# A change to a kernel

A Trainium2 kernel in raw Bass. Each change is traced through the code before it is run; then its result is given, and at the end why.

## The inputs

The reference program's inputs, by name, type and shape:

~~~text
L0_attn_x: float32 [4, 256, 256]
L0_attn_Wq: float32 [256, 256]
L0_attn_Wkv_down: float32 [64, 256]
L0_attn_Wk_up: float32 [256, 64]
L0_attn_Wv_up: float32 [256, 64]
L0_attn_Wo: float32 [256, 256]
L0_ffn_w_fc: float32 [1024, 256]
L0_ffn_w_proj: float32 [256, 1024]
~~~

## The kernel

This version passes the check below. Parts that the changes do not touch are left out, as marked.

~~~python
import concourse.bass as bass
from concourse import mybir
from contextlib import ExitStack
B, T, C, L, H, F = 4, 256, 256, 64, 16, 1024
HD = C // H
P = 128
WINDOW, SINK = 64, 4
TT_ = T // P
CC = C // P
FC = F // P
G = 4
NT = H // G
BLK = 64
VW = HD + 1
QB = 128.0
# ... lines 16 to 23 stand in the diff
    bf16, fp16 = mybir.dt.bfloat16, mybir.dt.float16
    ALU = mybir.AluOpType
# ... lines 26 to 28 left out
    with ctx:
        def sb(name, shape, dt):
            return ctx.enter_context(nc.sbuf_tensor(name, shape, dt))
        def sem(name):
            return ctx.enter_context(nc.semaphore(name))
# ... lines 34 to 37 left out
        mask1 = sb("mask1", [P, T - BLK], bf16)
        msink = sb("msink", [P, H * SINK], bf16)
        bias = sb("bias", [BIAS_ROWS, 2 * H + 1, P], bf16)
        mov = sb("mov", [BIAS_ROWS, T], bf16)
        rowlo = sb("rowlo", [P, 1], fp32)
# ... lines 43 to 49 stand in the diff
        wvu_r = sb("wvu_r", [P, CC, L], fp32)
# ... lines 51 to 78 stand in the diff
        ve1 = sb("ve1", [P, TT_], fp32)
        rs1 = sb("rs1", [P, TT_], fp32)
# ... lines 81 to 86 left out
        gx = sb("gx", [P, TT_], fp32)
        gxr = sb("gxr", [P, TT_], fp32)
# ... lines 89 to 99 stand in the diff
        KL = sb("KL", [P, NT, T], fp16)
        BDH = sb("BDH", [P, NT, P], fp16)
        BDL = sb("BDL", [P, NT, P], fp16)
        VH = sb("VH", [P, 3, H, VW], fp16)
        VL = sb("VL", [P, 3, H, VW], fp16)
        vs32 = sb("vs32", [H * SINK, H, HD], fp32)
        VSH = sb("VSH", [H * SINK, H, VW], fp16)
# ... lines 107 to 112 left out
        EH = sb("EH", [P, G, NT, T], fp16)
        EL = sb("EL", [P, G, NT, T], fp16)
        ES32 = sb("ES32", [H * SINK, T], fp32)
        ESH = sb("ESH", [H * SINK, T], fp16)
# ... lines 117 to 123 stand in the diff
        gl = sb("gl", [P, TT_, F], fp32)
        sth = sb("sth", [P, TT_, 2, 6], fp32)
# ... lines 126 to 137 left out
        ring = [ctx.enter_context(nc.psum_tensor(f"ring{i}", [P, 2, 512], fp32)) for i in range(3)]
        aux = ctx.enter_context(nc.psum_tensor("aux", [P, 512], fp32))
        acc = ctx.enter_context(nc.psum_tensor("acc", [P, 512], fp32))
        def stage(name, per):
            return sem(name), per, 0
        primed = []
        def primed_stage(name, per):
            primed.append(sem(name))
            return primed[-1], per, 1
        ld_id = sem("ld_id"); ld_const = sem("ld_const"); ld_w = [sem(f"ld_w{n}") for n in ("q", "kv", "ku", "vu", "o")]; ld_wf = sem("ld_wf"); ld_wp = sem("ld_wp")
        ld_x = stage("ld_x", 16); ld_res = stage("ld_res", 16); st_out = primed_stage("st_out", 16)
        memsets = sem("memsets")
# ... lines 150 to 162 stand in the diff
        gx_ok = stage("gx_ok", TT_); tx_ok = stage("tx_ok", TT_); a1_ok = stage("a1_ok", 1)
        pool_f = stage("pool_f", 4)
        s1 = stage("s1", 6); s1s = stage("s1s", 1); red1 = primed_stage("red1", 6); red1s = stage("red1s", 1)
# ... lines 166 to 172 stand in the diff
        xa_ok = primed_stage("xa_ok", TT_); o_ok = primed_stage("o_ok", TT_)
        DF, DB = 9, 11
        dve_f = stage("dve_f", DF); dve_b = stage("dve_b", DB)
        def wait(eng, st, b, k=None):
            s, per, start = st
            v = b * per + (per if k is None else k) + start
            if not isinstance(v, int) or v > start:
                eng.wait_ge(s, v)
        def wait_before(eng, st, b):
            wait(eng, st, b, 0)
# ... lines 183 to 187 left out
        out_v = out.rearrange("b (i p) c -> b p i c", p=P)
        USES = (
# ... lines 190 to 196 stand in the diff
        NU = len(USES)
        assert NU % 3 == 0
        AT = {(n, i): u for u, (n, i, _) in enumerate(USES)}
        def take(eng, name, i, b, back, front):
            u = AT[(name, i)]
# ... lines 202 to 232 left out
        def _(sp):
# ... lines 234 to 237 left out
            for dst, src in ((rowlo, c_rowlo), (gmask, c_gmask), (vsmask, c_vsmask), (idh, c_idh), (VSH, c_vsones),
# ... lines 239 to 241 left out
                sp.dma_start(view, src).then_inc(ld_const, 16)
            def body(b, back, front):
# ... lines 244 to 246 left out
                if back:
                    wait_before(sp, xa_ok, b)
                    sp.dma_start(xres[:], x_v[b]).then_inc(ld_res[0], 16)
# ... lines 250 to 254 left out
        def _(pool):
            for n, (dst, v) in enumerate(((neghalf, -0.5), (wsq, 0.0), (ones, 1.0), (BDH, 0.0), (BDL, 0.0),
                                          (VH, 1.0), (VL, 0.0), (VSL, 0.0))):
                nc.gpsimd.memset(dst[:], v).then_inc(memsets, 1)
            pool.wait_ge(memsets, N_SET)
# ... lines 260 to 268 stand in the diff
                wait(pool, exh, b, r + 1)
                if r == 0:
                    wait_before(pool, pv, b)
                at = (slice(None), slice(2 * gp, 2 * gp + 2), slice(2 * tp, 2 * tp + 2))
                nc.gpsimd.tensor_tensor(EL[at].rearrange("p g t q -> p g (t q)"), E32[:, r % 2],
                                        EH[at].rearrange("p g t q -> p g (t q)"), ALU.subtract).then_inc(el_ok[0], 1)
            def body(b, back, front):
                if front:
                    f = b + 1
                    wait_apart(pool, var1, f)
                    nc.gpsimd.tensor_scalar(ve1[:], mv1[:, :, 1], LN_EPS, None, ALU.add).then_inc(pool_f[0], 1)
                    wait(pool, pool_f, f, 1)
                    nc.gpsimd.tensor_tensor(rs1[:], ve1[:], neghalf[:, 0:TT_], ALU.pow).then_inc(rstd1[0], 1)
# ... lines 282 to 284 left out
                if front:
                    wait_apart(pool, gx_ok, f)
                    nc.gpsimd.tensor_scalar(ve2[:], mv2[:, :, 1], FFN_EPS, None, ALU.add).then_inc(pool_f[0], 1)
                    wait(pool, pool_f, f, 2)
                    nc.gpsimd.tensor_tensor(rs2[:], ve2[:], neghalf[:, 0:TT_], ALU.pow).then_inc(pool_f[0], 1)
                    wait(pool, pool_f, f, 3)
                    nc.gpsimd.tensor_tensor(ga1[:], rs2[:], gx[:], ALU.mult).then_inc(pool_f[0], 1)
# ... lines 292 to 296 left out
                    nc.gpsimd.tensor_scalar(a1[:], ga1[:], gam128[:, 0:1], None, ALU.mult).then_inc(a1_ok[0], 1)
                if back:
# ... lines 299 to 301 left out
                    nc.gpsimd.tensor_tensor(ESL[:], ES32[:], ESH[:], ALU.subtract).then_inc(els[0], 1)
                    for i in range(TT_):
                        wait_apart(pool, gh_ok, b, i + 1)
                        nc.gpsimd.tensor_scalar(veh[:, i:i + 1], mvh[:, i, 1:2], FFN_EPS, None, ALU.add).then_inc(pool_b[0], 1)
                        wait(pool, pool_b, b, 3 * i + 1)
                        nc.gpsimd.tensor_tensor(rsh[:, i:i + 1], veh[:, i:i + 1], neghalf[:, 0:1], ALU.pow).then_inc(pool_b[0], 1)
                        wait(pool, pool_b, b, 3 * i + 2)
                        nc.gpsimd.tensor_tensor(ga2[:, i:i + 1], rsh[:, i:i + 1], gh[:, i:i + 1], ALU.mult).then_inc(pool_b[0], 1)
# ... lines 310 to 312 left out
                        nc.gpsimd.tensor_scalar(a2[:, i:i + 1], ga2[:, i:i + 1], gam128[:, 1:2], None, ALU.mult).then_inc(a2_ok[0], 1)
            schedule(pool, body)
        @block.scalar
        def _(act):
            for n, (dst, src) in enumerate(((wq_r[:], wq.rearrange("(c p) k -> p c k", p=P)), (wkv_r[:], wkv),
                                            (wku_r[:], wku.rearrange("(c p) k -> p c k", p=P)),
# ... lines 319 to 325 stand in the diff
                rows = w.shape[0]
# ... lines 327 to 345 stand in the diff
                    for i in range(TT_):
                        wait(act, fc, b, i + 1)
# ... lines 348 to 350 left out
                        nc.scalar.activation(gl[:, i, :], ring[AT[("fc", i)] % 3][:].rearrange("p a n -> p (a n)"),
                                             ACT.Gelu, scale=a1[:, i:i + 1]).then_inc(gelu[0], 1)
                    for r in range(4):
# ... lines 354 to 358 left out
                        src = ring[AT[("p2", r)] % 3]
# ... lines 360 to 363 left out
                        nc.scalar.activation(E32[:, r % 2], src[:], ACT.Exp, scale=un[:, 0:1]).then_inc(ex[0], 1)
                        nc.scalar.activation(EH[at].rearrange("p g t q -> p g (t q)"), src[:], ACT.Exp, scale=un[:, 0:1]).then_inc(exh[0], 1)
                    wait(act, s2s, b)
                    for e in (ES32, ESH):
                        nc.scalar.activation(e[:], aux[0:H * SINK, 0:T], ACT.Exp, scale=un[0:H * SINK, 0:1]).then_inc(exs[0], 1)
# ... lines 369 to 371 left out
                if front:
                    wait(act, tr_x, f)
# ... lines 374 to 380 stand in the diff
                    if not back:
                        weights()
# ... lines 383 to 391 stand in the diff
                    nc.scalar.activation(qh[:], ring[AT[("f_q", 0)] % 3][:].rearrange("p a n -> p (a n)"), ACT.Copy).then_inc(qh_ok[0], 1)
                    wait(act, mm_k, f)
# ... lines 394 to 400 stand in the diff
                    else:
# ... lines 402 to 408 stand in the diff
                    for i in range(TT_):
                        wait(act, tr_h, b, i + 1)
                        if i == 0:
                            wait_before(act, pr, b)
                        nc.scalar.activation(t2h[:, i].rearrange("p k n -> p (k n)"), ring[AT[("t2T", i)] % 3][:].rearrange("p a n -> p (a n)"),
# ... lines 414 to 420 stand in the diff
                    nc.scalar.activation(tern[:, 1, c * C:(c + 1) * C], wpr_r[:, c // 4, (c % 4) * C:(c % 4 + 1) * C], ACT.Abs,
                                         accum_out=wsum[:, 1, c:c + 1]).then_inc(w_abs, 1)
            def weights_transposed():
                for c in range(CC):
                    act.wait_ge(w_tr, 4 + c)
                    nc.scalar.activation(fcT[:, c, :], ring[1 + c][:, 0, :].bitcast(fp16), ACT.Copy).then_inc(w_ev, 1)
            schedule(act, body)
        @block.vector
        def _(dve):
            def flat(t):
                return t.rearrange("p a n -> p (a n)")
            pro = [0]
            def did_pro(ins):
                pro[0] += 1
                ins.then_inc(dve_pro, 1)
            def settle_pro():
# ... lines 437 to 453 stand in the diff
                                        apply_absolute_value=True).then_inc(w_abs, 1)
            def weights():
                dve.wait_ge(w_tot, 1)
                did_pro(nc.vector.tensor_reduce(out=gam[:], in_=acc[:, 0:2 * FC].rearrange("p (a c) -> p a c", a=2), axis=AX.X, op=ALU.add))
                settle_pro()
                nc.vector.tensor_scalar(gam128[:], gam[:], 1.0 / (F * C * QB), None, ALU.mult).then_inc(means, 1)
# ... lines 460 to 464 left out
            def ternary(n):
# ... lines 466 to 468 left out
                nc.vector.scalar_tensor_tensor(out=tern[:, n], in0=w, scalar=thr[:, n:n + 1], in1=neg_t[:, n],
                                               op0=ALU.is_gt, op1=ALU.subtract).then_inc(w_tern, 1)
            def second_transposed():
                for j, slot in enumerate((acc, aux)):
                    dve.wait_ge(w_tr, 6 + j)
                    nc.vector.tensor_copy(prT[:, 4 * j:4 * j + 4, :], slot[:].bitcast(fp16).rearrange("p (k c) -> p k c", k=4)).then_inc(w_ev, 1)
            def body(b, back, front):
# ... lines 476 to 482 left out
                if back:
                    for r in range(6):
                        wait(dve, s1, b, r + 1)
                        src = ring[AT[("p1", r)] % 3]
# ... lines 487 to 502 left out
                    nc.vector.tensor_scalar(mhl[:, :, 0, :], mm[:], -1.0, None, ALU.mult).then_inc(m_ok[0], 1)
                    wait(dve, m_ok, b, 1)
                    nc.vector.scalar_tensor_tensor(out=mhl[:, :, 1, :], in0=mm[:], scalar=-1.0, in1=mhl[:, :, 0, :],
                                                   op0=ALU.mult, op1=ALU.subtract).then_inc(m_ok[0], 1)
                    wait(dve, mT, b)
                    wait_before(dve, s2s, b)
                    nc.vector.tensor_copy(mov[BLK:BLK + 2 * H, :], aux[BLK:BLK + 2 * H, 0:T // 2].bitcast(bf16)).then_inc(mT_ok[0], 1)
                if front:
# ... lines 511 to 520 left out
                    if back:
                        wait(dve, tr_x, b)
                    for i in range(TT_):
                        nc.vector.tensor_scalar(xn[:, i, :], xin[:, i, :], mv1[:, i, 0:1], rs1[:, i:i + 1],
                                                ALU.subtract, ALU.mult).then_inc(xn_ok[0], 1)
# ... lines 526 to 541 left out
                    did(nc.vector.reciprocal(gxr[:], gx[:]), "f")
                    settle("f")
# ... lines 544 to 549 stand in the diff
                        wait(dve, gelu, b, i + 1)
                        for j in range(2):
                            did(nc.vector.bn_stats(sth[:, i, j, :], gl[:, i, 512 * j:512 * j + 512]), "b")
                        settle("b", wait_apart)
                        did(nc.vector.bn_aggr(mvh[:, i, :], flat(sth[:, i])), "b")
                        settle("b")
                        nc.vector.tensor_scalar(nmh[:, i:i + 1], mvh[:, i, 0:1], -1.0, None, ALU.mult).then_inc(nm_ok[0], 1)
                    for i in range(TT_):
# ... lines 558 to 561 left out
                                                apply_absolute_value=True).then_inc(gh_ok[0], 1)
                        wait(dve, gh_ok, b, i + 1)
# ... lines 564 to 569 stand in the diff
                        o = (acc if i == 0 else aux)[:, 0:H * VW].rearrange("p (h d) -> p h d", h=H)
                        did(nc.vector.reciprocal(rden[:, i, :], o[:, :, HD]), "b")
# ... lines 572 to 585 stand in the diff
                    wait(dve, qh_ok, f)
                    if not back:
                        dve.wait_ge(ld_const, N_CONST)
                        dve.wait_ge(memsets, N_SET)
                    nc.vector.scalar_tensor_tensor(out=flat(Q), in0=qh[:], scalar=rowlo[:, 0:1],
# ... lines 591 to 598 stand in the diff
                        o = bass.AP(o.tensor, o.offset, [o.ap[0], [P + SINK, NT], [NT * SINK, G], [1, SINK]])
# ... lines 600 to 610 stand in the diff
                    nc.vector.tensor_tensor(VSL[:, :, 0:HD], vs32[:], VSH[:, :, 0:HD], ALU.subtract).then_inc(vs_ok[0], 1)
# ... lines 612 to 614 left out
                if back:
                    for i in range(TT_):
# ... lines 617 to 626 stand in the diff
                        wait(dve, pr, b, i + 1)
                        wait(dve, a2_ok, b, i + 1)
                        nc.vector.scalar_tensor_tensor(out=ob[:, i, :], in0=acc[:, i * C:(i + 1) * C], scalar=a2[:, i:i + 1],
                                                       in1=xat[:, i, :], op0=ALU.mult, op1=ALU.add).then_inc(o_ok[0], 1)
                assert not front or steps["f"] == DF, steps
# ... lines 632 to 634 left out
        def _(pe):
            def flat(t):
                return t.rearrange("p a n -> p (a n)")
# ... lines 638 to 642 left out
            last.then_inc(w_tr, 1)
            pe.wait_ge(ld_w[1], 16)
            for c in range(CC):
                nc.tensor.transpose(ring[1][:, 0, c * L:(c + 1) * L], wkv_r[:, c * P:(c + 1) * P], idf[0:L, 0:L])
            for n, w in enumerate((wku_r, wvu_r)):
                pe.wait_ge(ld_w[2 + n], 16)
# ... lines 649 to 662 stand in the diff
                nc.tensor.matmul(acc[:, 0:2 * FC], ones[:], flat(wsum), start=True, stop=True).then_inc(w_tot, 1)
            def weights():
                wait(pe, q_ok, 0)
                wait(pe, kl_ok, 0)
                pe.wait_ge(w_tern, 1)
                for c in range(CC):
# ... lines 669 to 671 left out
                    last.then_inc(w_tr, 1)
                pe.wait_ge(w_tern, 2)
                pe.wait_ge(means, 1)
                wait(pe, vs_ok, 0, 1)
                for j, slot in enumerate((acc, aux)):
# ... lines 677 to 680 left out
                    last.then_inc(w_tr, 1)
                pe.wait_ge(w_ev, N_EV + 4)
                pe.wait_ge(ld_const, N_CONST)
            def body(b, back, front):
                f = b + 1
                def slot(name, i=0):
                    return take(pe, name, i, b, back, front)
                def fc_tile(i):
                    if i == 0:
                        wait(pe, th_ok, b); wait(pe, tl_ok, b)
# ... lines 691 to 696 left out
                if back:
                    wait(pe, q_ok, b); wait(pe, kh_ok, b)
# ... lines 699 to 712 left out
                    wait(pe, vs_ok, b)
# ... lines 714 to 726 left out
                    wait(pe, mT_ok, b); wait(pe, kl_ok, b)
# ... lines 728 to 746 left out
                    nc.tensor.matmul(aux[:, 0:T], bias[:, 2 * H, :], mov[:], start=True, stop=False, skip_group_check=True)
                    for t in range(NT):
                        for K in (BDH, BDL):
                            last = nc.tensor.matmul(aux[:, 0:T], K[:, t, :], Q[:, t, :], start=False,
                                                    stop=(t == NT - 1 and K is BDL), skip_group_check=True)
                    last.then_inc(s2s[0], 1)
# ... lines 753 to 759 stand in the diff
                            nc.tensor.transpose(s[:, 0, c * T + i * P:c * T + (i + 1) * P], xn[:, i, c * P:(c + 1) * P], idf[:])
                    wait(pe, tx_ok, f)
                    for c in range(CC):
# ... lines 763 to 790 stand in the diff
                    wait(pe, exh, b)
# ... lines 792 to 798 stand in the diff
                                             start=(n == 0), stop=False, skip_group_check=True)
                        for h in range(H):
                            t, g = divmod(h, G)
                            parts = ((0, P, 0, 0),) if i == 0 else ((0, BLK, P, 1), (BLK, BLK, P + BLK, 2))
                            for p0, m, q0, v in parts:
# ... lines 804 to 820 stand in the diff
                    for i in range(TT_):
                        wait(pe, t2, b, i + 1)
                        s = slot("t2T", i)
# ... lines 824 to 826 left out
                    wait(pe, y_ok, b)
                    if front:
                        wait(pe, vs_ok, f)
# ... lines 830 to 833 left out
                    for i in range(TT_):
                        wait(pe, t2h_ok, b, i + 1)
                        wait(pe, t2l_ok, b, i + 1)
                        for k in range(FC):
                            for src in (t2h, t2l):
# ... lines 839 to 849 stand in the diff
    import numpy as np
# ... lines 851 to 875 left out
    mov[0:BLK] = np.tile(np.eye(BLK), (1, T // BLK))
# ... lines 877 to 903 left out
~~~

## The check

Each version is built for the chip and then run in the instruction-level simulator with its race detector on. The run must end, and the outputs must be finite and agree with the reference within bounds. A version can fail by a data race, a semaphore race, a deadlock, NaN or inf, wrong values, a read of memory that it has not written, or a refusal by the build. The simulator fills memory that was never written with NaN and refuses most reads of bytes that still belong to an earlier tile.

## Change 1, to the kernel above

~~~diff
--- before.py
+++ after.py
@@ -16,8 +16,9 @@
 LN_EPS, FFN_EPS = 1e-5, 1e-6
 BIAS_ROWS = BLK + 2 * H + SINK
 MASKED = -(2.0 ** 100)
-TOP = 2.0 ** 14
-LEAST = 2.0 ** -56
+NORM = 2.0 ** 8
+KV_SCALE = 2.0 ** -6
+LEAST = 2.0 ** -32
 def layer_kernel(nc, x, wq, wkv, wku, wvu, wo, wfc, wproj, c_idf, c_idh, c_idb, c_mask0, c_mask1,
                  c_msink, c_bias, c_mov, c_rowlo, c_gmask, c_vsmask, c_vsones, out):
     fp32, fp32r = mybir.dt.float32, mybir.dt.float32r
@@ -43,7 +44,7 @@
         gmask = sb("gmask", [P, G], fp32)
         vsmask = sb("vsmask", [H * SINK, H], fp32)
         ones = sb("ones", [P, P], fp32)
-        neghalf = sb("neghalf", [P, 3], fp32)
+        neghalf = sb("neghalf", [P, 5], fp32)
         wq_r = sb("wq_r", [P, CC, C], fp32)
         wkv_r = sb("wkv_r", [L, C], fp32)
         wku_r = sb("wku_r", [P, CC, L], fp32)
@@ -51,28 +52,28 @@
         wo_r = sb("wo_r", [P, CC, C], fp32)
         wfc_r = sb("wfc_r", [P, FC, C], fp32)
         wpr_r = sb("wpr_r", [P, CC, F], fp32)
-        wqT = sb("wqT", [P, CC, H, 2, HD], fp32)
-        wkvT = sb("wkvT", [P, CC, L], fp32)
-        wkT = sb("wkT", [L, H, 2, HD], fp32)
-        wvT = sb("wvT", [L, C], fp32)
-        woT = sb("woT", [P, CC, C], fp32)
+        wqT = sb("wqT", [P, 2, CC, H, 2, HD], fp16)
+        wkvT = sb("wkvT", [P, 2, CC, L], fp16)
+        wkT = sb("wkT", [L, 2, H, 2, HD], fp16)
+        wvT = sb("wvT", [L, 2, C], fp16)
+        woT = sb("woT", [P, 2, CC, C], fp16)
         neg_t = sb("neg_t", [P, 2, FC * C], fp16)
         tern = sb("tern", [P, 2, FC * C], fp16)
         fcT = sb("fcT", [P, CC, F], fp16)
         prT = sb("prT", [P, FC, C], fp16)
         wsum = sb("wsum", [P, 2, FC], fp32)
-        wsq = sb("wsq", [P, 4, 2], fp32)
-        junk = sb("junk", [P, 4, CC * C], bf16)
-        frob = sb("frob", [P, 4], fp32)
-        uvw = sb("uvw", [P, 3], fp32)
-        ruvw = sb("ruvw", [P, 3], fp32)
-        buvw = sb("buvw", [P, 3], fp32)
-        sc = sb("sc", [P, 3], fp32)
-        un = sb("un", [P, 2], fp32)
         gam = sb("gam", [P, 2], fp32)
         thr = sb("thr", [P, 2], fp32)
         nthr = sb("nthr", [P, 2], fp32)
         gam128 = sb("gam128", [P, 2], fp32)
+        wsq = sb("wsq", [P, 5, 2], fp32)
+        junk = sb("junk", [P, 5, CC * C], bf16)
+        sq = sb("sq", [P, 5], fp32)
+        rsq = sb("rsq", [P, 5], fp32)
+        root = sb("root", [P, 5], fp32)
+        sc = sb("sc", [P, 5], fp32)
+        rr = sb("rr", [P, 2], fp32)
+        un = sb("un", [P, 2], fp32)
         xin = sb("xin", [P, TT_, C], fp32)
         st1 = sb("st1", [P, TT_, 6], fp32)
         mv1 = sb("mv1", [P, TT_, 2], fp32)
@@ -89,11 +90,14 @@
         ga1 = sb("ga1", [P, TT_], fp32)
         a1 = sb("a1", [P, TT_], fp32)
         txs = sb("txs", [P, TT_, C], fp32)
-        xnT = sb("xnT", [P, CC, T], fp32)
+        xhT = sb("xhT", [P, CC, T], fp16)
+        xlT = sb("xlT", [P, CC, T], fp16)
         thT = sb("thT", [P, CC, T], fp16)
         tlT = sb("tlT", [P, CC, T], fp16)
-        latT = sb("latT", [L, T], fp32)
-        latS = sb("latS", [L, H, SINK], fp32)
+        latH = sb("latH", [L, T], fp16)
+        latL = sb("latL", [L, T], fp16)
+        latSH = sb("latSH", [L, H, SINK], fp16)
+        latSL = sb("latSL", [L, H, SINK], fp16)
         qh = sb("qh", [P, NT * T], fp16)
         Q = sb("Q", [P, NT, T], fp16)
         KH = sb("KH", [P, NT, T], fp16)
@@ -117,7 +121,8 @@
         ESL = sb("ESL", [H * SINK, T], fp16)
         rden = sb("rden", [P, TT_, H], fp32)
         y = sb("y", [P, TT_, C], fp32)
-        yT = sb("yT", [P, CC, T], fp32)
+        yhT = sb("yhT", [P, CC, T], fp16)
+        ylT = sb("ylT", [P, CC, T], fp16)
         xres = sb("xres", [P, TT_, C], fp32)
         xat = sb("xat", [P, TT_, C], fp32)
         ob = sb("ob", [P, TT_, C], fp32)
@@ -150,13 +155,13 @@
         N_SET = 8
         N_CONST = 16 * 11
         passed = sem("passed")
-        w_tr = sem("w_tr"); w_ev = sem("w_ev"); w_sq = sem("w_sq"); w_sqtot = sem("w_sqtot"); bounds = sem("bounds"); roots = sem("roots"); scales = sem("scales"); undo = sem("undo"); w_abs = sem("w_abs"); w_tot = sem("w_tot"); w_tern = sem("w_tern")
+        w_tr = sem("w_tr"); w_ev = sem("w_ev"); w_sq = sem("w_sq"); w_lo = sem("w_lo"); w_sqtot = sem("w_sqtot"); bounds = sem("bounds"); roots = sem("roots"); scales = sem("scales"); undo = sem("undo"); w_abs = sem("w_abs"); w_tot = sem("w_tot"); w_tern = sem("w_tern")
         dve_pro = sem("dve_pro"); means = sem("means")
         pool_pro = sem("pool_pro")
         tr_x = stage("tr_x", 1); mm_lat = stage("mm_lat", 1); mm_q = stage("mm_q", 1)
         mm_k = stage("mm_k", 1); mm_v = stage("mm_v", 1); mm_vs = stage("mm_vs", 1)
-        xnT_ok = stage("xnT_ok", 1); th_ok = stage("th_ok", 1); tl_ok = stage("tl_ok", 1)
-        lat_ok = stage("lat_ok", 2); qh_ok = stage("qh_ok", 1); q_ok = stage("q_ok", 1)
+        xh_ok = stage("xh_ok", 1); xl_ok = stage("xl_ok", 1); th_ok = stage("th_ok", 1); tl_ok = stage("tl_ok", 1)
+        lath_ok = stage("lath_ok", 2); latl_ok = stage("latl_ok", 2); qh_ok = stage("qh_ok", 1); q_ok = stage("q_ok", 1)
         kh_ok = stage("kh_ok", 1); kl_ok = stage("kl_ok", 1); bd_ok = stage("bd_ok", 2)
         vh_ok = stage("vh_ok", 1); v_ok = stage("v_ok", 1); vs_ok = stage("vs_ok", 3)
         var1 = stage("var1", TT_); rstd1 = stage("rstd1", 1); xn_ok = stage("xn_ok", TT_)
@@ -166,7 +171,7 @@
         m_ok = stage("m_ok", 2); mT = primed_stage("mT", 1); mT_ok = stage("mT_ok", 1)
         s2 = stage("s2", 4); s2s = primed_stage("s2s", 1); ex = primed_stage("ex", 4); exh = stage("exh", 4); el_ok = primed_stage("el_ok", 4); exs = stage("exs", 2); els = stage("els", 1)
         pv = primed_stage("pv", TT_); y_ok = stage("y_ok", TT_); tr_y = primed_stage("tr_y", 1)
-        yT_ok = stage("yT_ok", 1); mm_wo = primed_stage("mm_wo", 1)
+        yh_ok = stage("yh_ok", 1); yl_ok = stage("yl_ok", 1); mm_wo = primed_stage("mm_wo", 1)
         fc = stage("fc", TT_); gelu = primed_stage("gelu", TT_); nm_ok = stage("nm_ok", TT_); ch_ok = stage("ch_ok", TT_); t2 = primed_stage("t2", TT_); gh_ok = stage("gh_ok", TT_)
         tr_h = stage("tr_h", TT_); t2h_ok = stage("t2h_ok", TT_); t2l_ok = primed_stage("t2l_ok", TT_)
         pr = primed_stage("pr", TT_); a2_ok = primed_stage("a2_ok", TT_); pool_b = stage("pool_b", 6)
@@ -190,7 +195,7 @@
             [("p1", r, [(red1, r + 1)]) for r in range(6)]
             + [("fc", i, [(gelu, i + 1)]) for i in range(TT_)]
             + [("p2", r, [(exh, r + 1)]) for r in range(4)]
-            + [("f_tr", 0, [(xnT_ok, 1), (th_ok, 1), (tl_ok, 1)]), ("f_q", 0, [(q_ok, 1)]),
+            + [("f_tr", 0, [(xl_ok, 1), (tl_ok, 1)]), ("f_q", 0, [(q_ok, 1)]),
                ("f_k", 0, [(kl_ok, 1)]), ("f_v", 0, [(v_ok, 1)])]
             + [("t2T", i, [(t2l_ok, i + 1)]) for i in range(TT_)]
         )
@@ -260,9 +265,9 @@
             for s in primed:
                 pool.sem_inc(s, 1)
             pool.wait_ge(bounds, 1)
-            nc.gpsimd.tensor_tensor(ruvw[:], uvw[:], neghalf[:], ALU.pow).then_inc(pool_pro, 1)
+            nc.gpsimd.tensor_tensor(rsq[:], sq[:], neghalf[:], ALU.pow).then_inc(pool_pro, 1)
             pool.wait_ge(pool_pro, 1)
-            nc.gpsimd.tensor_tensor(buvw[:], uvw[:], ruvw[:], ALU.mult).then_inc(roots, 1)
+            nc.gpsimd.tensor_tensor(root[:], sq[:], rsq[:], ALU.mult).then_inc(roots, 1)
             def low_half(b, r):
                 gp, tp = divmod(r, 2)
                 wait(pool, ex, b, r + 1)
@@ -319,7 +324,7 @@
                                             (wvu_r[:], wvu.rearrange("(c p) k -> p c k", p=P)),
                                             (wo_r[:], wo.rearrange("(c p) k -> p c k", p=P)))):
                 act.dma_start(dst, src).then_inc(ld_w[n], 16)
-            for n, w in enumerate((wq_r, wkv_r, wku_r, wvu_r)):
+            for n, w in enumerate((wq_r, wkv_r, wku_r, wvu_r, wo_r)):
                 act.wait_ge(ld_w[n], 16)
                 if n == 0:
                     act.wait_ge(memsets, N_SET)
@@ -327,19 +332,17 @@
                 flat = w[:].rearrange("p a k -> p (a k)") if len(w.shape) == 3 else w[:]
                 nc.scalar.activation(junk[0:rows, n, 0:flat.shape[1]], flat, ACT.Square, accum_out=wsq[0:rows, n, 0:1]).then_inc(w_sq, 1)
             act.wait_ge(w_tr, 1)
-            act.wait_ge(scales, 2)
+            act.wait_ge(scales, 1)
             for c in range(CC):
-                for d in range(2):
-                    nc.scalar.activation(wqT[:, c, :, d, :], ring[0][:, c, 0:C].rearrange("p (h e) -> p h e", h=H),
-                                         ACT.Copy, scale=sc[:, 0:1]).then_inc(w_ev, 1)
+                nc.scalar.activation(wqT[:, 0, c, :, :, :], ring[0][:, c, 0:C].rearrange("p (h e) -> p h e", h=H).unsqueeze(2).to_broadcast([P, H, 2, HD]),
+                                     ACT.Copy, scale=sc[:, 0:1]).then_inc(w_ev, 1)
             act.wait_ge(w_tr, 2)
-            nc.scalar.activation(wkvT[:], ring[1][:, 0, 0:CC * L].rearrange("p (c l) -> p c l", c=CC), ACT.Copy).then_inc(w_ev, 1)
-            for d in range(2):
-                nc.scalar.activation(wkT[:, :, d, :], ring[1][0:L, 1, 0:C].rearrange("p (h e) -> p h e", h=H),
-                                     ACT.Copy, scale=sc[0:L, 1:2]).then_inc(w_ev, 1)
-            nc.scalar.activation(wvT[:], ring[1][0:L, 1, C:2 * C], ACT.Copy, scale=sc[0:L, 2:3]).then_inc(w_ev, 1)
+            nc.scalar.activation(wkvT[:, 0], ring[1][:, 0, 0:CC * L].rearrange("p (c l) -> p c l", c=CC), ACT.Copy, scale=sc[:, 1:2]).then_inc(w_ev, 1)
+            nc.scalar.activation(wkT[:, 0], ring[1][0:L, 1, 0:C].rearrange("p (h e) -> p h e", h=H).unsqueeze(2).to_broadcast([L, H, 2, HD]),
+                                 ACT.Copy, scale=sc[0:L, 2:3]).then_inc(w_ev, 1)
+            nc.scalar.activation(wvT[:, 0], ring[1][0:L, 1, C:2 * C], ACT.Copy, scale=sc[0:L, 3:4]).then_inc(w_ev, 1)
             act.wait_ge(w_tr, 3)
-            nc.scalar.activation(woT[:], ring[2][:, :, 0:C], ACT.Copy).then_inc(w_ev, 1)
+            nc.scalar.activation(woT[:, 0], ring[2][:, :, 0:C], ACT.Copy, scale=sc[:, 4:5]).then_inc(w_ev, 1)
             def body(b, back, front):
                 f = b + 1
                 if back:
@@ -374,7 +377,7 @@
                     src = ring[AT[("f_tr", 0)] % 3]
                     if back:
                         wait(act, mm_q, b)
-                    nc.scalar.activation(xnT[:], src[:, 0, :].rearrange("p (c t) -> p c t", c=CC), ACT.Copy).then_inc(xnT_ok[0], 1)
+                    nc.scalar.activation(xhT[:], src[:, 0, :].rearrange("p (c t) -> p c t", c=CC), ACT.Copy).then_inc(xh_ok[0], 1)
                     if back:
                         wait(act, fc, b)
                     nc.scalar.activation(thT[:], src[:, 1, :].rearrange("p (c t) -> p c t", c=CC), ACT.Copy).then_inc(th_ok[0], 1)
@@ -383,9 +386,9 @@
                     wait(act, mm_lat, f)
                     if back:
                         wait(act, mm_vs, b)
-                    nc.scalar.activation(latT[:], aux[0:L, 0:T], ACT.Copy).then_inc(lat_ok[0], 1)
-                    nc.scalar.activation(latS[:], aux[0:L, 0:SINK].unsqueeze(1).to_broadcast([L, H, SINK]),
-                                         ACT.Copy).then_inc(lat_ok[0], 1)
+                    nc.scalar.activation(latH[:], aux[0:L, 0:T], ACT.Copy).then_inc(lath_ok[0], 1)
+                    nc.scalar.activation(latSH[:], aux[0:L, 0:SINK].unsqueeze(1).to_broadcast([L, H, SINK]),
+                                         ACT.Copy).then_inc(lath_ok[0], 1)
                     wait(act, mm_q, f)
                     if back:
                         wait(act, q_ok, b)
@@ -394,7 +397,7 @@
                     if back:
                         wait(act, s2s, b)
                     nc.scalar.activation(KH[:].rearrange("p t n -> p (t n)"), ring[AT[("f_k", 0)] % 3][:].rearrange("p a n -> p (a n)"),
-                                         ACT.Copy).then_inc(kh_ok[0], 1)
+                                         ACT.Copy, scale=KV_SCALE).then_inc(kh_ok[0], 1)
                     wait(act, mm_v, f)
                     if back:
                         wait(act, pv, b)
@@ -402,7 +405,7 @@
                         act.wait_ge(memsets, N_SET)
                     slot = ring[AT[("f_v", 0)] % 3]
                     nc.scalar.activation(VH[:, :, :, 0:HD], slot[:].rearrange("p a n -> p (a n)")[:, 0:3 * C]
-                                         .rearrange("p (j h d) -> p j h d", j=3, h=H), ACT.Copy).then_inc(vh_ok[0], 1)
+                                         .rearrange("p (j h d) -> p j h d", j=3, h=H), ACT.Copy, scale=KV_SCALE).then_inc(vh_ok[0], 1)
                     if not back:
                         weights_transposed()
                 if back:
@@ -414,7 +417,7 @@
                                              ACT.Copy).then_inc(t2h_ok[0], 1)
                     wait(act, tr_y, b)
                     wait_before(act, mm_wo, b)
-                    nc.scalar.activation(yT[:], aux[:].rearrange("p (c t) -> p c t", c=CC), ACT.Copy).then_inc(yT_ok[0], 1)
+                    nc.scalar.activation(yhT[:], aux[:].rearrange("p (c t) -> p c t", c=CC), ACT.Copy).then_inc(yh_ok[0], 1)
             def weights():
                 act.wait_ge(ld_wp, 16)
                 for c in range(FC):
@@ -437,17 +440,26 @@
                 dve.wait_ge(dve_pro, pro[0])
             def scale_factors():
                 dve.wait_ge(w_sqtot, 1)
-                did_pro(nc.vector.tensor_copy(frob[:], acc[:, 0:8].rearrange("p (a c) -> p a c", a=4)[:, :, 0]))
+                nc.vector.tensor_scalar(sq[:], acc[:, 0:10].rearrange("p (a c) -> p a c", a=5)[:, :, 0], LEAST, None, ALU.max).then_inc(bounds, 1)
+                dve.wait_ge(roots, 1)
+                nc.vector.tensor_scalar(sc[:], rsq[:], NORM, None, ALU.mult).then_inc(scales, 1)
+                did_pro(nc.vector.tensor_scalar(rr[:, 0:1], root[:, 0:1], root[:, 2:3], 1.0 / (NORM ** 2 * HD ** 0.5), ALU.mult, ALU.mult))
+                did_pro(nc.vector.tensor_scalar(rr[:, 1:2], root[:, 4:5], root[:, 3:4], NORM ** -2, ALU.mult, ALU.mult))
                 settle_pro()
-                did_pro(nc.vector.tensor_scalar(uvw[:, 0:1], frob[:, 0:1], float(C) / HD, LEAST, ALU.mult, ALU.max))
-                did_pro(nc.vector.tensor_scalar(uvw[:, 1:3], frob[:, 2:4], frob[:, 1:2], float(C), ALU.mult, ALU.mult))
-                settle_pro()
-                nc.vector.tensor_scalar(uvw[:, 1:3], uvw[:, 1:3], LEAST, None, ALU.max).then_inc(bounds, 1)
-                dve.wait_ge(roots, 1)
-                nc.vector.tensor_scalar(sc[:, 0:1], ruvw[:, 0:1], TOP / HD ** 0.5, None, ALU.mult).then_inc(scales, 1)
-                nc.vector.tensor_scalar(sc[:, 1:3], ruvw[:, 1:3], TOP, None, ALU.mult).then_inc(scales, 1)
-                nc.vector.tensor_scalar(un[:, 0:1], buvw[:, 0:1], buvw[:, 1:2], TOP ** -2, ALU.mult, ALU.mult).then_inc(undo, 1)
-                nc.vector.tensor_scalar(un[:, 1:2], buvw[:, 2:3], 1.0 / TOP, None, ALU.mult).then_inc(undo, 1)
+                nc.vector.tensor_scalar(un[:], rr[:], root[:, 1:2], 1.0 / (NORM * KV_SCALE), ALU.mult, ALU.mult).then_inc(undo, 1)
+            def weight_low_halves():
+                def low(ev, k, lo, src, hi):
+                    dve.wait_ge(w_ev, ev)
+                    nc.vector.scalar_tensor_tensor(out=lo, in0=src, scalar=sc[0:src.shape[0], k:k + 1], in1=hi,
+                                                   op0=ALU.mult, op1=ALU.subtract).then_inc(w_lo, 1)
+                for c in range(CC):
+                    for d in range(2):
+                        low(1 + c, 0, wqT[:, 1, c, :, d, :], ring[0][:, c, 0:C].rearrange("p (h e) -> p h e", h=H), wqT[:, 0, c, :, d, :])
+                low(3, 1, wkvT[:, 1], ring[1][:, 0, 0:CC * L].rearrange("p (c l) -> p c l", c=CC), wkvT[:, 0])
+                for d in range(2):
+                    low(5, 2, wkT[:, 1, :, d, :], ring[1][0:L, 1, 0:C].rearrange("p (h e) -> p h e", h=H), wkT[:, 0, :, d, :])
+                low(5, 3, wvT[:, 1], ring[1][0:L, 1, C:2 * C], wvT[:, 0])
+                low(6, 4, woT[:, 1], ring[2][:, :, 0:C], woT[:, 0])
             def weight_sums():
                 dve.wait_ge(ld_wf, 16)
                 nc.vector.tensor_reduce(out=wsum[:, 0, :], in_=wfc_r[:], axis=AX.X, op=ALU.add,
@@ -544,6 +556,7 @@
                     for i in range(TT_):
                         nc.vector.tensor_scalar(txs[:, i, :], cx[:, i, :], gxr[:, i:i + 1], QB, ALU.mult, ALU.mult).then_inc(tx_ok[0], 1)
                     if not back:
+                        weight_low_halves()
                         weight_sums()
                 if back:
                     for i in range(TT_):
@@ -564,6 +577,17 @@
                         did(nc.vector.reciprocal(ghr[:, i:i + 1], gh[:, i:i + 1]), "b")
                         settle("b")
                         nc.vector.tensor_scalar(t2s[:, i, :], ch[:, i, :], ghr[:, i:i + 1], QB, ALU.mult, ALU.mult).then_inc(t2[0], 1)
+                if front:
+                    wait(dve, tr_x, f)
+                    src = ring[AT[("f_tr", 0)] % 3]
+                    wait(dve, xh_ok, f)
+                    nc.vector.tensor_tensor(xlT[:], src[:, 0, :].rearrange("p (c t) -> p c t", c=CC), xhT[:], ALU.subtract).then_inc(xl_ok[0], 1)
+                    wait(dve, th_ok, f)
+                    nc.vector.tensor_tensor(tlT[:], src[:, 1, :].rearrange("p (c t) -> p c t", c=CC), thT[:], ALU.subtract).then_inc(tl_ok[0], 1)
+                    wait(dve, mm_lat, f)
+                    wait(dve, lath_ok, f)
+                    nc.vector.tensor_tensor(latL[:], aux[0:L, 0:T], latH[:], ALU.subtract).then_inc(latl_ok[0], 1)
+                    nc.vector.tensor_tensor(latSL[:], aux[0:L, 0:SINK].unsqueeze(1).to_broadcast([L, H, SINK]), latSH[:], ALU.subtract).then_inc(latl_ok[0], 1)
                 if back:
                     for i in range(TT_):
                         wait(dve, pv, b, i + 1)
@@ -572,14 +596,9 @@
                         settle("b")
                         if i == 0:
                             wait_before(dve, tr_y, b)
-                        nc.vector.scalar_tensor_tensor(out=y[:, i, :].rearrange("p (h d) -> p h d", h=H), in0=o[:, :, 0:HD], scalar=un[:, 1:2],
-                                                       in1=rden[:, i, :].unsqueeze(2).to_broadcast([P, H, HD]),
-                                                       op0=ALU.mult, op1=ALU.mult).then_inc(y_ok[0], 1)
+                        nc.vector.tensor_tensor(y[:, i, :].rearrange("p (h d) -> p h d", h=H), o[:, :, 0:HD],
+                                                rden[:, i, :].unsqueeze(2).to_broadcast([P, H, HD]), ALU.mult).then_inc(y_ok[0], 1)
                 if front:
-                    wait(dve, tr_x, f)
-                    src = ring[AT[("f_tr", 0)] % 3]
-                    wait(dve, th_ok, f)
-                    nc.vector.tensor_tensor(tlT[:], src[:, 1, :].rearrange("p (c t) -> p c t", c=CC), thT[:], ALU.subtract).then_inc(tl_ok[0], 1)
                     if not back:
                         weights()
                         ternary(0)
@@ -591,8 +610,8 @@
                                                    in1=ring[AT[("f_q", 0)] % 3][:].rearrange("p a n -> p (a n)"),
                                                    op0=ALU.mult, op1=ALU.add).then_inc(q_ok[0], 1)
                     wait(dve, kh_ok, f)
-                    nc.vector.tensor_tensor(flat(KL), ring[AT[("f_k", 0)] % 3][:].rearrange("p a n -> p (a n)"),
-                                            flat(KH), ALU.subtract).then_inc(kl_ok[0], 1)
+                    nc.vector.scalar_tensor_tensor(out=flat(KL), in0=ring[AT[("f_k", 0)] % 3][:].rearrange("p a n -> p (a n)"), scalar=KV_SCALE,
+                                                   in1=flat(KH), op0=ALU.mult, op1=ALU.subtract).then_inc(kl_ok[0], 1)
                     wait(dve, kl_ok, f)
                     for d, s in ((BDH, KH), (BDL, KL)):
                         o = flat(d).rearrange("p (t n) -> p t n", t=NT)
@@ -600,11 +619,12 @@
                         nc.vector.tensor_tensor(o, s[:, :, 0:SINK].unsqueeze(2).to_broadcast([P, NT, G, SINK]),
                                                 gmask[:].unsqueeze(1).unsqueeze(3).to_broadcast([P, NT, G, SINK]), ALU.mult).then_inc(bd_ok[0], 1)
                     wait(dve, vh_ok, f)
-                    nc.vector.tensor_tensor(VL[:, :, :, 0:HD], ring[AT[("f_v", 0)] % 3][:].rearrange("p a n -> p (a n)")[:, 0:3 * C]
-                                            .rearrange("p (j h d) -> p j h d", j=3, h=H), VH[:, :, :, 0:HD], ALU.subtract).then_inc(v_ok[0], 1)
+                    nc.vector.scalar_tensor_tensor(out=VL[:, :, :, 0:HD], in0=ring[AT[("f_v", 0)] % 3][:].rearrange("p a n -> p (a n)")[:, 0:3 * C]
+                                                   .rearrange("p (j h d) -> p j h d", j=3, h=H), scalar=KV_SCALE, in1=VH[:, :, :, 0:HD],
+                                                   op0=ALU.mult, op1=ALU.subtract).then_inc(v_ok[0], 1)
                     wait(dve, mm_vs, f)
-                    nc.vector.tensor_tensor(vs32[:], aux[0:H * SINK, 0:C].rearrange("p (h d) -> p h d", h=H),
-                                            vsmask[:].unsqueeze(2).to_broadcast([H * SINK, H, HD]), ALU.mult).then_inc(vs_ok[0], 1)
+                    nc.vector.scalar_tensor_tensor(out=vs32[:], in0=aux[0:H * SINK, 0:C].rearrange("p (h d) -> p h d", h=H), scalar=KV_SCALE,
+                                                   in1=vsmask[:].unsqueeze(2).to_broadcast([H * SINK, H, HD]), op0=ALU.mult, op1=ALU.mult).then_inc(vs_ok[0], 1)
                     wait(dve, vs_ok, f, 1)
                     nc.vector.tensor_copy(VSH[:, :, 0:HD], vs32[:]).then_inc(vs_ok[0], 1)
                     wait(dve, vs_ok, f, 2)
@@ -617,10 +637,14 @@
                         wait(dve, t2h_ok, b, i + 1)
                         nc.vector.tensor_tensor(t2l[:, i].rearrange("p k n -> p (k n)"), ring[AT[("t2T", i)] % 3][:].rearrange("p a n -> p (a n)"),
                                                 t2h[:, i].rearrange("p k n -> p (k n)"), ALU.subtract).then_inc(t2l_ok[0], 1)
+                    wait(dve, yh_ok, b)
+                    wait_before(dve, mm_wo, b)
+                    nc.vector.tensor_tensor(ylT[:], aux[:].rearrange("p (c t) -> p c t", c=CC), yhT[:], ALU.subtract).then_inc(yl_ok[0], 1)
                     wait(dve, mm_wo, b)
                     wait(dve, ld_res, b)
                     for i in range(TT_):
-                        nc.vector.tensor_tensor(xat[:, i, :], aux[:, i * C:(i + 1) * C], xres[:, i, :], ALU.add).then_inc(xa_ok[0], 1)
+                        nc.vector.scalar_tensor_tensor(out=xat[:, i, :], in0=aux[:, i * C:(i + 1) * C], scalar=un[:, 1:2],
+                                                       in1=xres[:, i, :], op0=ALU.mult, op1=ALU.add).then_inc(xa_ok[0], 1)
                     wait(dve, xa_ok, b)
                     wait_before(dve, st_out, b)
                     for i in range(TT_):
@@ -649,14 +673,15 @@
                 for r in range(CC):
                     last = nc.tensor.transpose(ring[1][0:L, 1, n * C + r * P:n * C + (r + 1) * P], w[:, r, :], idf[:])
             last.then_inc(w_tr, 1)
-            pe.wait_ge(w_sq, 4)
-            nc.tensor.matmul(acc[:, 0:8], ones[:], flat(wsq), start=True, stop=True).then_inc(w_sqtot, 1)
             pe.wait_ge(ld_w[4], 16)
             for c in range(CC):
                 for r in range(CC):
                     last = nc.tensor.transpose(ring[2][:, c, r * P:(r + 1) * P], wo_r[:, r, c * P:(c + 1) * P], idf[:])
             last.then_inc(w_tr, 1)
-            N_EV = 4 + 1 + 2 + 1 + 1
+            pe.wait_ge(w_sq, 5)
+            nc.tensor.matmul(acc[:, 0:10], ones[:], flat(wsq), start=True, stop=True).then_inc(w_sqtot, 1)
+            N_EV, N_LO = 6, 9
+            HALVES = ((0, 0), (0, 1), (1, 0))
             def weight_totals():
                 pe.wait_ge(w_abs, 1 + FC)
                 pe.wait_ge(bounds, 1)
@@ -753,7 +778,7 @@
                 if front:
                     s = slot("f_tr")
                     if not back:
-                        pe.wait_ge(w_ev, N_EV)
+                        pe.wait_ge(w_lo, N_LO)
                     wait(pe, xn_ok, f)
                     for c in range(CC):
                         for i in range(TT_):
@@ -763,28 +788,30 @@
                         for i in range(TT_):
                             last = nc.tensor.transpose(s[:, 1, c * T + i * P:c * T + (i + 1) * P], txs[:, i, c * P:(c + 1) * P], idf[:])
                     last.then_inc(tr_x[0], 1)
+                def q_products():
+                    s = slot("f_q")
+                    for t in range(NT):
+                        for n, (x_half, w_half) in enumerate(HALVES):
+                            for c in range(CC):
+                                last = nc.tensor.matmul(s[:, t // 2, (t % 2) * T:(t % 2 + 1) * T],
+                                                        wqT[:, w_half, c, G * t:G * t + G].rearrange("p h d e -> p (h d e)"), (xhT, xlT)[x_half][:, c, :],
+                                                        start=(n == 0 and c == 0), stop=(n == 2 and c == CC - 1), skip_group_check=True)
+                                if (t, n, c) != (NT - 1, 2, CC - 1):
+                                    yield
+                    last.then_inc(mm_q[0], 1)
                 if front:
-                    wait(pe, xnT_ok, f)
+                    wait(pe, xh_ok, f)
+                    wait(pe, xl_ok, f)
                     if back:
                         wait(pe, exs, b)
-                    for c in range(CC):
-                        last = nc.tensor.matmul(aux[0:L, 0:T], wkvT[:, c, :], xnT[:, c, :], start=(c == 0), stop=(c == CC - 1))
+                    for n, (x_half, w_half) in enumerate(HALVES):
+                        for c in range(CC):
+                            last = nc.tensor.matmul(aux[0:L, 0:T], wkvT[:, w_half, c, :], (xhT, xlT)[x_half][:, c, :],
+                                                    start=(n == 0 and c == 0), stop=(n == 2 and c == CC - 1))
                     last.then_inc(mm_lat[0], 1)
                     if not back:
                         weight_totals()
-                    s = slot("f_q")
-                    for t in range(NT):
-                        for c in range(CC):
-                            last = nc.tensor.matmul(s[:, t // 2, (t % 2) * T:(t % 2 + 1) * T],
-                                                    wqT[:, c, G * t:G * t + G].rearrange("p h d e -> p (h d e)"), xnT[:, c, :],
-                                                    start=(c == 0), stop=(c == CC - 1), skip_group_check=True)
-                    last.then_inc(mm_q[0], 1)
-                    wait(pe, lat_ok, f)
-                    s = slot("f_k")
-                    for t in range(NT):
-                        last = nc.tensor.matmul(s[:, t // 2, (t % 2) * T:(t % 2 + 1) * T],
-                                                wkT[:, G * t:G * t + G].rearrange("p h d e -> p (h d e)"), latT[:], start=True, stop=True)
-                    last.then_inc(mm_k[0], 1)
+                q_steps = q_products() if front else iter(())
                 if back:
                     wait(pe, exs, b)
                     wait(pe, els, b)
@@ -792,7 +819,7 @@
                     wait(pe, el_ok, b)
                     wait_before(pe, o_ok, b)
                     if front:
-                        wait(pe, lat_ok, f)
+                        wait(pe, latl_ok, f)
                     for i, o in ((0, acc), (1, aux)):
                         for n, (e, v) in enumerate(((ESH, VSH), (ESH, VSL), (ESL, VSH))):
                             nc.tensor.matmul(o[:, 0:H * VW], e[:, i * P:(i + 1) * P], v[:].rearrange("p h d -> p (h d)"),
@@ -804,17 +831,35 @@
                                 for e, w in ((EH, VH), (EH, VL), (EL, VH)):
                                     last = nc.tensor.matmul(o[p0:p0 + m, h * VW:(h + 1) * VW], e[:, g, t, q0:q0 + m], w[:, v, h, :],
                                                             start=False, stop=True, skip_group_check=True)
+                            if h % 2:
+                                next(q_steps, None)
+                                if i == 1 or h % 4 == 3:
+                                    next(q_steps, None)
                         last.then_inc(pv[0], 1)
+                for _ in q_steps:
+                    pass
                 if front:
+                    wait(pe, lath_ok, f)
+                    wait(pe, latl_ok, f)
+                    s = slot("f_k")
+                    for t in range(NT):
+                        for n, (l_half, w_half) in enumerate(HALVES):
+                            last = nc.tensor.matmul(s[:, t // 2, (t % 2) * T:(t % 2 + 1) * T],
+                                                    wkT[:, w_half, G * t:G * t + G].rearrange("p h d e -> p (h d e)"), (latH, latL)[l_half][:],
+                                                    start=(n == 0), stop=(n == 2), skip_group_check=True)
+                    last.then_inc(mm_k[0], 1)
                     if back:
                         wait(pe, y_ok, b)
                     s = slot("f_v")
                     for j in range(3):
-                        last = nc.tensor.matmul(s[:, j // 2, (j % 2) * C:(j % 2 + 1) * C], latT[:, BLK * j:BLK * j + P],
-                                                wvT[:], start=True, stop=True)
+                        for n, (l_half, w_half) in enumerate(HALVES):
+                            last = nc.tensor.matmul(s[:, j // 2, (j % 2) * C:(j % 2 + 1) * C], (latH, latL)[l_half][:, BLK * j:BLK * j + P],
+                                                    wvT[:, w_half], start=(n == 0), stop=(n == 2), skip_group_check=True)
                     last.then_inc(mm_v[0], 1)
-                    nc.tensor.matmul(aux[0:H * SINK, 0:C], latS[:].rearrange("p h s -> p (h s)"), wvT[:],
-                                     start=True, stop=True).then_inc(mm_vs[0], 1)
+                    for n, (l_half, w_half) in enumerate(HALVES):
+                        last = nc.tensor.matmul(aux[0:H * SINK, 0:C], (latSH, latSL)[l_half][:].rearrange("p h s -> p (h s)"), wvT[:, w_half],
+                                                start=(n == 0), stop=(n == 2))
+                    last.then_inc(mm_vs[0], 1)
                 if not back:
                     weights()
                 if back:
@@ -839,11 +884,13 @@
                                 last = nc.tensor.matmul(acc[:, i * C:(i + 1) * C], src[:, i, k, :], prT[:, k, :],
                                                         start=(k == 0 and src is t2h), stop=(k == FC - 1 and src is t2l), skip_group_check=True)
                         last.then_inc(pr[0], 1)
-                    wait(pe, yT_ok, b)
-                    for i in range(TT_):
-                        for c in range(CC):
-                            last = nc.tensor.matmul(aux[:, i * C:(i + 1) * C], yT[:, c, i * P:(i + 1) * P], woT[:, c, :],
-                                                    start=(c == 0), stop=(c == CC - 1), skip_group_check=True)
+                    wait(pe, yh_ok, b)
+                    wait(pe, yl_ok, b)
+                    for i in range(TT_):
+                        for n, (y_half, w_half) in enumerate(HALVES):
+                            for c in range(CC):
+                                last = nc.tensor.matmul(aux[:, i * C:(i + 1) * C], (yhT, ylT)[y_half][:, c, i * P:(i + 1) * P], woT[:, w_half, c, :],
+                                                        start=(n == 0 and c == 0), stop=(n == 2 and c == CC - 1), skip_group_check=True)
                     last.then_inc(mm_wo[0], 1)
             schedule(pe, body)
 def shape_constants():
~~~

### Trace

1. The diff in order.
 - `neghalf` becomes [P, 5].
 - Weights become fp16 with a half index. `wsq`, `junk`, `sq`, `rsq`, `root`, `sc` get five columns. `xhT/xlT`, `latH/latL`, `latSH/latSL`, `yhT/ylT` replace fp32 buffers.
 - Semaphores: `w_lo`, `xh_ok`, `xl_ok`, `lath_ok`, `latl_ok`, `yh_ok`, `yl_ok`. The f_tr release becomes `xl_ok`, `tl_ok`.
 - ACT: fifth square, scaled high halves. DVE: new scale factors, `weight_low_halves`, low halves of x, lat and y; `un[:, 1:2]` moves from y to xat.
 - PE: three-product sums; q is a generator spread through PV, and f_k moves after PV.

2. Do the weight counts close? ACT increments `w_ev` for wq twice, then wkv (3), wk (4), wv (5), wo (6); N_EV = 6. The DVE calls `low(1 + c, ...)`, `low(3, ...)`, `low(5, ...)` three times and `low(6, ...)`: 4 + 1 + 2 + 1 + 1 = 9 = N_LO. Later, two ACT and two DVE increments give 10 = `N_EV + 4`.

3. Can ACT and DVE collide in a bank there? The Trainium skill's PSUM page calls two engines on one bank and quadrant an error, reads included. The ring[0] low of bank c starts after that bank's ACT copy, while ACT reads the other bank. ring[1] bank 0 is read after count 3, while ACT is in bank 1. wk and wv share ring[1] bank 1, and both lows wait for 5. ring[2] waits for 6. No pair overlaps.

4. Prologue cycle? ACT squares five weights after their loads, PE does all transposes (`w_tr` 3), then `pe.wait_ge(w_sq, 5)` and `w_sqtot`. DVE writes `sq` and `bounds`; Pool computes `rsq`, `root`; DVE writes `sc`, `scales` = 1; ACT waits for exactly 1. PE never waits for ACT copies before this. The call site of `scale_factors` is left out. `acc` is rewritten by `weight_totals` only after `pe.wait_ge(bounds, 1)`.

5. Is `sc` safe on the same engine? The vector page says DRAIN does not make same-engine read-after-write safe. `low` waits on `w_ev`, whose ACT copies waited on `scales`, so the chain covers it. `rr` is covered by `settle_pro()`. Unwritten rows of `wsq` for wkv (rows 64 to 127) hold Pool's 0.0 memset.

6. `undo` formerly rose to 2 and now rises to 1 with `nc.vector.tensor_scalar(un[:], ...)`. Every printed line lacks its waiter. A left-out wait for 2 would hang; a wait for 1 would be right. The lines are not shown, so no fault is concluded.

7. Algebra. Scores carry NORM for q, NORM for lat, NORM·KV_SCALE for K: 2^18 in all. `un[:, 0]` = root0·root2·root1 / (NORM^3·KV_SCALE·4), which matches. The output carries lat, v, KV_SCALE and wo; `un[:, 1]` has root4·root3·root1 over the same product. Range: with |xn| near 16 and Frobenius-normalised weights, |lat| ≤ 256·16 = 4096, and K or V ≤ 4096·256/64 = 16384, below fp16's maximum. y is an average of V, so it is bounded too. High plus low drops only low·low.

8. x halves, steady trip b to f. Does DVE overwrite `xlT` before mm_q of b has read it? It waits for `xh_ok` f, and ACT wrote xhT after `wait(act, mm_q, b)`. `tlT` follows `th_ok`, after `fc` b. ring[0] is AT 12; f_v is AT 15, also ring[0], and waits for `xl_ok` and `tl_ok`, each of which follows the ACT read.

9. lat halves. ACT writes latH and latSH after `mm_vs` b, which on PE follows the last reads of all four buffers. DVE waits for `lath_ok` f, both increments, before reading aux, so the two engines do not share the bank. PE's next aux write is PV with i = 1, behind `wait(pe, latl_ok, f)`; in the prologue it is mm_vs, behind the same wait.

10. Cycle around PV? DVE reaches xlT after t2 of b, which, as far as the print shows, needs only gelu and fc, before f_tr on PE. mm_lat needs `exs` b, which ACT does before `tr_x`. latL needs mm_lat and lath; then PV runs, then DVE's `pv` wait. ACT waits at mm_q meanwhile, but PV's ACT inputs `exh` and `exs` are already done. f_v waits for `y_ok` b, which DVE issues before `qh_ok`. No cycle is found.

11. Generator. It has 4·3·2 = 24 matmuls and 23 yields. Calls: i = 0 makes 8 + 4 = 12, i = 1 makes 16. The 24th call issues the last matmul, increments `mm_q`, and returns the None default. Its `last` is local, so `last.then_inc(pv[0], 1)` keeps PV's matmul. f_q is AT 13, ring[1], after p2 r = 2. In the prologue `w_lo` 9 covers ring[1], and the drain loop issues everything.

12. Do interleaved groups clear each other's bits? The q sums write ring[1], not acc or aux. Within a ring[1] bank, t = 0 finishes all six matmuls before t = 1 sets start, and its data survives a bit clear. f_k and f_v likewise finish one group before the next starts.

13. The y tail. ACT copies yhT after `tr_y`; DVE waits for `yh_ok` before reading aux; PE waits for both halves before mm_wo overwrites aux. DVE's t2l work precedes ylT, and PE's transposes precede both. xat waits for `mm_wo`. ylT's old reader is the previous mm_wo, covered by `wait_before(dve, mm_wo, b)`.

14. Operands. Each new `scalar_tensor_tensor` has one PSUM tensor and one SBUF tensor. VL's j and h dims merge (stride H·VW), leaving two free dims. ACT's broadcast source has three free dims, as its output does. PE pairs are fp16 with fp16. Space grows by about 1 KiB (`junk`), the fp16 pairs equalling the fp32 buffers they replace.

15. Nothing printed fails. The riskiest new access is DVE's latL read of aux between ACT and PV, closed by `wait(dve, lath_ok, f)` and `wait(pe, latl_ok, f)`. The remaining doubt is the unseen waiter on `undo`. The forecast is a pass.

Verdict before the run: it passes the check (chance of passing: 77 in 100).

### Result

The version passed the check.

## Why change 1 passed

A near version failed with a data race:

~~~text
PsumBankConflict: PSUM bank conflict (core 0): DVE READ(ring1) and the earlier Activation READ(ring1) both use PSUM bank 3, partitions 0-31, and nothing orders them: the earlier instruction is Activation instruction #15 and engine DVE is only synchronized with Activation instructions through #14.
Prior Instruction I-313 : ACT Activation out=[dt.float16@wvT_set:[[512, 64], [1, 256]]] in=[dt.float32@ring1_set+768:[[1024, 64], [1, 256]], 0, dt.float32@sc_set+3:[[5, 64], [1, 1]], 0] func=ActivationFunctionType.Copy  update:S[w_ev]++1
[cut]
~~~

From that version to this one:

~~~diff
--- before.py
+++ after.py
@@ -458,5 +458,5 @@
                 low(3, 1, wkvT[:, 1], ring[1][:, 0, 0:CC * L].rearrange("p (c l) -> p c l", c=CC), wkvT[:, 0])
                 for d in range(2):
-                    low(4, 2, wkT[:, 1, :, d, :], ring[1][0:L, 1, 0:C].rearrange("p (h e) -> p h e", h=H), wkT[:, 0, :, d, :])
+                    low(5, 2, wkT[:, 1, :, d, :], ring[1][0:L, 1, 0:C].rearrange("p (h e) -> p h e", h=H), wkT[:, 0, :, d, :])
                 low(5, 3, wvT[:, 1], ring[1][0:L, 1, C:2 * C], wvT[:, 0])
                 low(6, 4, woT[:, 1], ring[2][:, :, 0:C], woT[:, 0])
@@ -578,14 +578,4 @@
                         settle("b")
                         nc.vector.tensor_scalar(t2s[:, i, :], ch[:, i, :], ghr[:, i:i + 1], QB, ALU.mult, ALU.mult).then_inc(t2[0], 1)
-                if back:
-                    for i in range(TT_):
-                        wait(dve, pv, b, i + 1)
-                        o = (acc if i == 0 else aux)[:, 0:H * VW].rearrange("p (h d) -> p h d", h=H)
-                        did(nc.vector.reciprocal(rden[:, i, :], o[:, :, HD]), "b")
-                        settle("b")
-                        if i == 0:
-                            wait_before(dve, tr_y, b)
-                        nc.vector.tensor_tensor(y[:, i, :].rearrange("p (h d) -> p h d", h=H), o[:, :, 0:HD],
-                                                rden[:, i, :].unsqueeze(2).to_broadcast([P, H, HD]), ALU.mult).then_inc(y_ok[0], 1)
                 if front:
                     wait(dve, tr_x, f)
@@ -599,4 +589,15 @@
                     nc.vector.tensor_tensor(latL[:], aux[0:L, 0:T], latH[:], ALU.subtract).then_inc(latl_ok[0], 1)
                     nc.vector.tensor_tensor(latSL[:], aux[0:L, 0:SINK].unsqueeze(1).to_broadcast([L, H, SINK]), latSH[:], ALU.subtract).then_inc(latl_ok[0], 1)
+                if back:
+                    for i in range(TT_):
+                        wait(dve, pv, b, i + 1)
+                        o = (acc if i == 0 else aux)[:, 0:H * VW].rearrange("p (h d) -> p h d", h=H)
+                        did(nc.vector.reciprocal(rden[:, i, :], o[:, :, HD]), "b")
+                        settle("b")
+                        if i == 0:
+                            wait_before(dve, tr_y, b)
+                        nc.vector.tensor_tensor(y[:, i, :].rearrange("p (h d) -> p h d", h=H), o[:, :, 0:HD],
+                                                rden[:, i, :].unsqueeze(2).to_broadcast([P, H, HD]), ALU.mult).then_inc(y_ok[0], 1)
+                if front:
                     if not back:
                         weights()
~~~

The tightest place is `ring[1][0:L, 1, ...]`. One PSUM bank there holds both transposed wk and wv. ACT copies wk (`w_ev` 4) and then wv (`w_ev` 5).

In the near version `low(4, 2, wkT[:, 1, :, d, :], ...)` let the DVE read that bank after count 4. The message names the pair: ACT instruction #15, the `wvT` copy with `update:S[w_ev]++1`, and a DVE read of ring1, bank 3, partitions 0-31, with the DVE synchronized only through #14. Both accesses are reads of different columns. The PSUM page's rule still counts them: two engines on one bank and quadrant at once collide, reads included. Now `low(5, 2, ...)` waits for the wv copy too.

The near diff also moved the y block. Before, the DVE waited `wait(dve, pv, b, i + 1)` ahead of writing `latL`, while PE issues the PV products only after `wait(pe, latl_ok, f)`. On a trip with both back and front that is a cycle; this follows from the code, and the message shown reports only the bank conflict. In the passing order the `latL` and `latSL` writes come first. They wait on `lath_ok`, so ACT has finished reading aux, and PE overwrites aux only after `latl_ok`.

On a chip. No chip run of this version is shown, and a pass in the simulator leaves that open.

The trace in hindsight. The forecast was right. Step 3 decided it: "wk and wv share ring[1] bank 1, and both lows wait for 5". Steps 9 and 10 closed the order of `latL` against PV.

One slip, in step 7: `un[:, 1]` is said to stand "over the same product", just given as NORM^3·KV_SCALE·4. It stands over NORM^3·KV_SCALE; only `rr[:, 0:1]` has the factor `HD ** 0.5` = 4. The code is right for both.

Step 6 left the unseen waiter on `undo` open; the pass excludes a wait for 2. Step 10's "needs only gelu and fc" for t2 is too narrow: t2 reads `ch`, which ACT writes after its exps of b, so it also needs `s2` and `s2s`, still before f_tr on PE. Step 13's order of the y transposes rests on left-out lines; the pass shows no hang or race there.

To carry over. When a second engine starts reading PSUM regions that another engine is evacuating, make its wait cover the other engine's last access to the same bank, not only the columns it needs. When a reader is moved beside a wait on PE, check that PE does not wait for that reader first.
